# A change to a kernel

A Trainium2 kernel in raw Bass. Each change is traced through the code before it is run; then its result is given, and at the end why.

## The inputs

From the reference program:

~~~python
kernel_name = 'mk_decoder_preln_d1_seqx_r4_80fc40'
~~~

The reference program's inputs, by name, type and shape:

~~~text
x: float32 [8, 256, 512]
ctx_512: float32 [8, 256, 128]
L0_attn_Wq: float32 [512, 512]
L0_attn_Wkv: float32 [512, 256]
L0_attn_Wo: float32 [512, 512]
L0_attn_bo: float32 [512]
L0_ffn_gate_w: float32 [32, 512]
L0_ffn_gate_bias: float32 [32]
L0_ffn_w1: float32 [32, 512, 256]
L0_ffn_w2: float32 [32, 256, 512]
L0_ffn_w3: float32 [32, 512, 256]
L0_ffn_shared_gate: float32 [512, 512]
L0_ffn_shared_up: float32 [512, 512]
L0_ffn_shared_down: float32 [512, 512]
~~~

## The kernel

This version passes the check below. Parts that the changes do not touch are left out, as marked.

~~~python
import numpy as np
import concourse.bass as bass
from concourse import mybir
from contextlib import ExitStack
F32 = mybir.dt.float32
F32R = mybir.dt.float32r
BF16 = mybir.dt.bfloat16
U32 = mybir.dt.uint32
ALU = mybir.AluOpType
ACT = mybir.ActivationFunctionType
AX = mybir.AxisListType
P = 128
B, S, D = 8, 256, 512
N = B * S
NT = N // P
DC = D // P
H, KVH, HD = 16, 4, 32
REP = H // KVH
GLOB = 64
SQ = S - GLOB
XH, XKV, XD = 32, 8, 16
XREP = XH // XKV
NE, TOPK, F, CAP = 32, 4, 256, 128
# ... lines 24 to 27 left out
SPLIT_ROWS = 3 * HD
ALIBI_ROWS = 4
SHIFT_ROWS = 2
XSPLIT_ROWS = 6 * XD
EU = 5
FETCH = 8
RING = 6
XRING = 3
# ... lines 36 to 50 left out
def constants():
# ... lines 52 to 56 left out
    slope = ((2.0 ** -0.5) ** np.arange(1, H + 1)).astype(np.float32)
# ... lines 58 to 61 left out
    wide = np.ones((1, SQ), np.float32)
    q_rows = np.stack([-s_hi[:, None] * wide, -(slope - s_hi)[:, None] * wide, l_hi, lift - l_hi])
    k_rows = np.ones((SHIFT_ROWS + ALIBI_ROWS, 2, KVH, P), np.float32)
# ... lines 65 to 74 left out
    return {"c_masks": masks, "c_mats": mats, "c_qrows": q_rows.astype(np.float32), "c_krows": k_rows,
            "c_small": small, "c_token": token, "c_slots": slots}
def build(nc, x, ctx, wq, wkv, wo, bo, gw, gb, w1, w2, w3, sg, su, sd,
          c_masks, c_mats, c_qrows, c_krows, c_small, c_token, c_slots, out):
# ... lines 79 to 87 left out
    with st:
        xnd = dram("xnd", [N, D])
        slot_table = dram("slot_table", [NE * CAP, 2], U32)
        res = sb("res", [P, RING * 2 * D])
        gw_s = sb("gw_s", [P, DC, NE])
        ident = sb("ident", [P, P])
# ... lines 94 to 103 left out
        bo_s = sb("bo_s", [P, D])
        qs = sb("qs", [P, H, SQ], F32R)
        ks = sb("ks", [P, 2, KVH, P], F32R)
        ARENA = 35328
        arena = sb("arena", [P, ARENA + XRING * DC * S])
        xt3 = arena[:, ARENA:].rearrange("p (b c n) -> p b c n", b=XRING, c=DC)
        top = [0]
        def place(cols, dt=F32):
            a = arena[:, top[0]:top[0] + cols]
            top[0] += cols
            assert top[0] <= ARENA, top[0]
# ... lines 115 to 117 left out
        wq_s = place(DC * D).rearrange("p (c n) -> p c n", c=DC)
        wkv_s = place(DC * 2 * P).rearrange("p (c n) -> p c n", c=DC)
        wo_s = place(DC * D).rearrange("p (c n) -> p c n", c=DC)
        xn1, xn2 = place(2 * D), place(2 * D)
        xt_at = top[0]
        xt = place(DC * S).rearrange("p (c n) -> p c n", c=DC)
# ... lines 124 to 129 left out
        at = place(DC * S).rearrange("p (c n) -> p c n", c=DC)
        xn3 = place(2 * D)
        ox_at = top[0]
        qf = place(DC * SQ).rearrange("p (c n) -> p c n", c=DC)
        qh = place(DC * SQ, dt=F32R).rearrange("p (c n) -> p c n", c=DC)
        ql = place(DC * SQ, dt=F32R).rearrange("p (c n) -> p c n", c=DC)
        ox = arena[:, ox_at:ox_at + XKV * S]
        xr_at = top[0]
        xr = place(DC * S)
        xp = [place(DC * S // 2, dt=BF16) for _ in range(3)]
        kr = place(S)
        kp = [place(S // 2, dt=BF16) for _ in range(3)]
        qxs = place(XH * S // 2, dt=BF16).rearrange("p (h n) -> p h n", h=XH)
        kxs = [place(XKV * S // 2, dt=BF16).rearrange("p (h n) -> p h n", h=XKV) for _ in range(2)]
        vx = place(2 * XKV * 2 * XD).rearrange("p (t h c) -> p t h c", t=2, h=XKV)
        ex_at = top[0]
        ex = [place(512) for _ in range(4)]
# ... lines 147 to 152 stand in the diff
        ht_sh = place(DC * S).rearrange("p (c n) -> p c n", c=DC)
        th_sh = place(S)
        gate_sh, up_sh = place(S), place(S)
        down_sh = arena[:, top[0] - 2 * S:top[0]]
        assert top[0] == ARENA, top[0]
        nxh, nxl = sb("nxh", [XH, S], BF16), sb("nxl", [XH, S], BF16)
        nmx = sb("nmx", [H, SQ])
        nmh, nml = sb("nmh", [H, SQ], F32R), sb("nml", [H, SQ], F32R)
        stats = {n: (sb(f"bnst{n}", [P, 2, 6]), sb(f"mv{n}", [P, 2, 2]), sb(f"rstd{n}", [P, 2])) for n in (1, 2, 3)}
        shift = {n: sb(f"shift{n}", [P, 2]) for n in (1, 3)}
        power = sb("power", [P, 2])
        asum = sb("asum", [P, 2])
        mx = sb("mx", [P, 2 * H])
        mxx = sb("mxx", [P, 2 * XH])
        rd = sb("rd", [P, SQ])
# ... lines 168 to 182 left out
        seen = sb("seen", [P, NE])
# ... lines 184 to 188 left out
        top[0] = 0
        h13, h2 = [], []
        for r in range(EU):
            h13.append(place(2 * DC * F).rearrange("p (a c f) -> p a c f", a=2, c=DC))
            h2.append(place(2 * D).rearrange("p (c n) -> p c n", c=2))
        xgt = [place(D).rearrange("p (c n) -> p c n", c=DC) for r in range(2)]
        th_e = [place(F) for r in range(2)]
        he = [place(F) for r in range(2)]
        hte = [place(2 * P).rearrange("p (c n) -> p c n", c=2) for r in range(2)]
        ye = [place(D) for r in range(2)]
        fetched = [place(D) for r in range(FETCH)]
        assert top[0] <= attention_top
        iw = sb("iw", [P, NE * 2], U32)
        pt, qa, qx, va, vb = ps("pt", 1024), ps("qa", 1024), ps("qx", 1024), ps("va", 512), ps("vb", 512)
        abank = [qa[:, 0:512], qa[:, 512:1024]]
        xbank = [qx[:, 0:512], qx[:, 512:1024]]
        quad = abank + xbank
# ... lines 206 to 212 stand in the diff
            wo_done c_t c_hi c_rem c_mid c_split vx_ready kxs_in n_t n_hi n_rem n_mid n_split
            qxs1_in qxs2_in xs_unit x_max xm_t x_rows xshift_in xst_unit xe_ready xpv_done ox_ready xo_t x2
            xnd_out t3_t xt3_ready g_mm gl_ready g_t th_ready chosen dve iw_in
            pos_t slot_ready sdat_ready init_out sc_out
            sh_gu sh_th sh_free sh_sig sh_ga sh_h sh_down sh_added
            xe_t xe_tr up_done th_done ga_done h_done ht_t ht_ready down_done y_ready""".split()
        s = {n: sem(n) for n in names}
        final_out = [sem(f"final_out{b}") for b in range(B)]
        late_in = {b: sem(f"x{b}_in") for b in range(RING, B)}
        wg_in = [sem(f"wg_in{r}") for r in range(EU)]
# ... lines 223 to 225 left out
        def tile(b, t, n=1):
            at_ = b % RING * (2 * D) + t * D
            return res[:, at_:at_ + n * D]
# ... lines 229 to 256 left out
        def hold(engine, semaphore, count):
            if isinstance(count, int):
# ... lines 259 to 263 left out
            engine.wait_ge(s["const_ready"], 1)
# ... lines 265 to 275 left out
        def query_half(engine, half, m, part):
            engine.dma_start(qxs[m:XSPLIT_ROWS:6, half * XHH:half * XHH + XHH],
                             xp[part][:, half * 2 * S:half * 2 * S + 2 * S]).then_inc(s[f"qxs{half + 1}_in"], 16)
# ... lines 279 to 282 left out
        def _(sp):
            def go(dst, src, signal):
                sp.dma_start(dst, src).then_inc(s[signal], 16)
            rows = x.rearrange("b (u p) d -> p (b u) d", p=P)
            out_rows = out.rearrange("b (u p) d -> p (b u) d", p=P)
            def tokens(b):
                return tile(b, 0, 2).rearrange("p (t d) -> p t d", t=2)
            def expert_in(e):
                r = e % EU
                for a, w in enumerate((w1, w3)):
# ... lines 293 to 315 stand in the diff
                    hold(sp, s["c_t"], k)
                    hold(sp, s["vx_ready"], k)
                    go(ctx_s.rearrange("p (t n) -> p t n", t=2),
                       ctx[bass.ds(k, 1)].rearrange("o (t p) n -> p (o t) n", p=P), "ctx_in")
                    hold(sp, s["k_split"], k + 1)
                    for m, part in enumerate((kh, kl, kh)):
                        for blk, j0 in enumerate((P, GLOB)):
                            go(ks[m:SPLIT_ROWS:3, blk].bitcast(F32), part.bitcast(F32)[:, j0:j0 + P], "ks_in")
# ... lines 324 to 329 stand in the diff
                       xn3.rearrange("p (t d) -> p t d", t=2), "xnd_out")
                if a:
                    sp.wait_ge(s["c_split"], k + 1)
                    if k >= 2:
                        sp.wait_ge(s["xst_unit"], k * XU - XU)
                    for m, part in enumerate((0, 1, 0, 1, 2, 0)):
                        go(kxs[k % 2][m:XSPLIT_ROWS:6], kp[part], "kxs_in")
                if k + 1 in late_in:
                    sp.wait_ge(final_out[k + 1 - RING], 16)
                    sp.dma_start(tokens(k + 1), rows[:, 2 * k + 2:2 * k + 4]).then_inc(late_in[k + 1], 16)
                if k == B:
                    sp.wait_ge(s["n_t"], B)
                    sp.wait_ge(s["vx_ready"], B)
                    for e in range(3):
                        expert_in(e)
                if x:
                    hold(sp, s["x_rows"], k)
                    go(qxs[96:97], nxh[:], "xshift_in")
                    go(qxs[97:98], nxl[:], "xshift_in")
                if a:
                    hold(sp, s["m_rows"], k + 1)
                    go(qs[100:101].bitcast(F32), nmh[:].bitcast(F32), "shift_in")
                    go(qs[101:102].bitcast(F32), nml[:].bitcast(F32), "shift_in")
                    if x:
                        sp.wait_ge(s["xst_unit"], k * XU - XU // 2)
                    for m, part, signal in Q_ROWS:
                        sp.wait_ge(s[signal], k + 1)
                        query_half(sp, 0, m, part)
                    if x:
                        sp.wait_ge(s["xst_unit"], k * XU)
                    for m, part, _ in Q_ROWS[:3]:
                        query_half(sp, 1, m, part)
            sp.wait_ge(s["t3_t"], B * 2)
            sp.wait_ge(s["xnd_out"], B * 16)
            for e in range(3, EU):
                expert_in(e)
            for b in range(POOLED // 6, B):
                sp.wait_ge(s["sh_added"], b * 2 + 2)
                sp.dma_start(out_rows[:, b * 2:b * 2 + 2], tokens(b)).then_inc(final_out[b], 16)
            for e in range(EU, NE):
                sp.wait_ge(s["down_done"], e - EU + 1)
                expert_in(e)
        @block.gpsimd
        def _(pool):
            def norm_scale(n, count):
                pool.wait_ge(s[f"ln{n}_stats"], count)
                nc.gpsimd.tensor_tensor(stats[n][2][:], stats[n][1][:, :, 1], power[:], ALU.pow
                                        ).then_inc(s[f"ln{n}_rstd"], 1)
            def norm_shift(n, count):
# ... lines 379 to 398 stand in the diff
                if up:
                    n = hiddens_before(i)
                    nc.gpsimd.tensor_scalar(th_sh, th_sh, 1.0, None, ALU.add).then_inc(s["sh_sig"], 1)
                    pool.wait_ge(s["sh_sig"], n + 1)
                    nc.gpsimd.tensor_tensor(th_sh, th_sh, gate_sh, ALU.mult).then_inc(s["sh_ga"], 1)
                    pool.wait_ge(s["sh_ga"], n + 1)
                    if m == 0:
                        pool.wait_ge(s["sh_down"], b * 2)
                    nc.gpsimd.tensor_tensor(ht_sh[:, m, :], th_sh, up_sh, ALU.mult).then_inc(s["sh_h"], 1)
                else:
                    nc.gpsimd.tensor_tensor(tile(b, m), tile(b, m), down_sh, ALU.add).then_inc(s["sh_added"], 1)
                    if m == 1:
                        pool.wait_ge(s["sh_added"], b * 2 + 2)
                        pool.dma_start(out.rearrange("b (u p) d -> p (b u) d", p=P)[:, b * 2:b * 2 + 2],
                                       tile(b, 0, 2).rearrange("p (t d) -> p t d", t=2)
                                       ).then_inc(final_out[b], 16)
# ... lines 415 to 420 stand in the diff
                    op.then_inc(s["bo_added"], 1)
                for v in range(XU):
                    for i in pieces_ending(k, v):
                        shared_out(i)
                if n:
                    norm_scale(1, k + 2)
                    norm_shift(1, k + 2)
                if a:
                    norm_scale(2, k + 1)
                if x:
                    norm_scale(3, k)
                    norm_shift(3, k)
                if g:
                    pool.wait_ge(s["slot_ready"], k - 1)
                    if isinstance(k, int) and k == 2:
                        pool.wait_ge(s["init_out"], 16)
                    nc.gpsimd.tensor_copy(sdat[:, :, 0].rearrange("p (t k) -> p t k", t=2),
                                          token[:, bass.ds(k * 2 - 4, 2)].unsqueeze(2).broadcast_to([P, 2, TOPK])
                                          ).then_inc(s["sdat_ready"], 1)
                    hold(pool, s["sdat_ready"], k - 1)
                    for c in range(2 * TOPK):
                        nc.gpsimd.indirect_dma_start(
                            slot_table, bass.IndirectOffsetOnAxis(ap=slot_u[:, c:c + 1], axis=0), sdat[:, c, :], None,
# ... lines 444 to 449 left out
            pool.dma_start(iw[:].rearrange("p (e c) -> p e c", c=2), slot_table.rearrange("(e p) c -> p e c", p=CAP)
# ... lines 451 to 475 left out
        def _(act):
            def copy(dst, src, signal, func=ACT.Copy, **kw):
                nc.scalar.activation(dst, src, func, **kw).then_inc(s[signal], 1)
            def norm_apply(n, b, dst):
                act.wait_ge(s[f"ln{n}_shift"], b + 1)
                for t in range(2):
                    op = nc.scalar.activation(dst[:, t * D:t * D + D], tile(b, t), ACT.Identity,
                                              bias=shift[n][:, t:t + 1], scale=stats[n][2][:, t:t + 1])
                op.then_inc(s[f"xn{n}"], 1)
            def token_sums(b, part=None):
                for p in range(3) if part is None else [part]:
                    if p == 0:
                        act.wait_ge(s["xn1"], b + 1)
                    if p < 2:
                        copy(junk, xn1[:, p * D:p * D + D], "abs_sum", ACT.Abs, accum_out=asum[:, p:p + 1])
# ... lines 491 to 510 stand in the diff
                if up:
                    n = hiddens_before(i)
                    act.wait_ge(s["sh_gu"], n + 1)
                    act.wait_ge(s["sh_h"], n)
                    act.wait_ge(s["sh_added"], downs_before(i))
                    nc.scalar.activation(th_sh, bank[:, 0:S], ACT.Tanh, scale=0.5)
                    nc.scalar.activation(gate_sh, bank[:, 0:S], ACT.Copy, scale=0.5)
                    copy(up_sh, bank[:, S:2 * S], "sh_free")
                else:
                    act.wait_ge(s["sh_down"], downs_before(i) + 1)
                    act.wait_ge(s["sh_h"], hiddens_before(i))
                    act.wait_ge(s["sh_added"], downs_before(i))
                    copy(down_sh, bank, "sh_free")
            def shared_tanh(i):
                if piece(i)[1]:
# ... lines 526 to 528 left out
                    copy(th_sh, bank_of(i)[:, 0:S], "sh_th", ACT.Tanh, scale=0.5)
            @pipelined(act)
            def _(k, a, x, g, n):
                if a:
                    act.wait_ge(s["cw_t"], k + 1)
                    copy(cwb, qa[:, 0:S], "cwb_ready", scale=float(HD) ** -0.5)
                    act.wait_ge(s["k_t"], k + 1)
                    act.wait_ge(s["ks_in"], k * 96)
                    nc.scalar.activation(kh, va[:, 0:S], ACT.Copy)
                    copy(vt, va[:, S:2 * S], "vt_ready")
                    act.wait_ge(s["q_scaled"], k + 1)
                    copy(qh, qf, "q_hi")
                if g:
# ... lines 542 to 545 left out
                    norm_apply(3, k - 2, xn3)
                def third_out(t):
# ... lines 548 to 550 left out
                    copy(xt3[:, (k - 2) % XRING, :, t * P:t * P + P],
                         pt[:, 0:512].rearrange("p (c n) -> p c n", c=DC), "xt3_ready")
                for v in range(XU):
                    if a and v == AT_CONTEXT - 3:
                        act.wait_ge(s["v_t"], k + 1)
                        copy(vs, va[:, 0:3 * P].rearrange("p (s n) -> p s n", s=3), "v_ready")
                    if a and v == AT_CONTEXT + 1:
                        act.wait_ge(s["c_t"], k + 1)
                        copy(kp[0], va[:, 0:S], "c_hi")
                    if a and v == AT_CONTEXT + 3:
                        act.wait_ge(s["c_rem"], k + 1)
                        copy(kp[1], kr, "c_mid")
# ... lines 563 to 566 left out
                    if g and v == AT_LOGITS + DC:
# ... lines 568 to 570 left out
                        copy(gl[:], vb[0:NE, 0:S], "gl_ready")
                    if g and v == AT_LOGITS + DC + 2:
# ... lines 573 to 575 left out
                        copy(sc[:], vb[:, S:S + 2 * NE].rearrange("p (t e) -> p t e", t=2), "th_ready", ACT.Tanh,
# ... lines 577 to 583 left out
                def cross(v):
# ... lines 585 to 587 left out
                    copy(ex[v % 4], xbank[v % 2], "xe_ready", ACT.Exp, scale=float(XD) ** -0.5)
                    if v % 8 == 1 and v > 8:
                        pair_out(v // 8 - 1)
                def pair_out(pair):
                    act.wait_ge(s["xpv_done"], k * XW - XW + pair * 4 + 4)
                    copy(ox[:, pair * 512:pair * 512 + 512], vb[:, :], "ox_ready")
                def tokens_out():
                    act.wait_ge(s["x_t"], k + 2)
                    copy(xt, qa[:].rearrange("p (c n) -> p c n", c=DC), "xt_ready")
# ... lines 597 to 599 left out
                for j in range(AU):
                    if a:
                        act.wait_ge(s["st_unit"], k * AU + j + 1)
                        if j >= 4:
                            act.wait_ge(s["pv_done"], k * KVH + (j - 4) // 2 + 1)
                        copy(e4[j % 4], abank[j % 2], "e_ready", ACT.Exp)
                    if x:
                        cross(LEAD + j)
                if n and not x:
                    norm_apply(1, k + 1, xn1)
                    token_sums(k + 1)
                if x:
                    for v in range(LEAD + AU, XU):
                        cross(v)
                        if n and v == 15:
                            norm_apply(1, k + 1, xn1)
                        if n and v == 16:
                            token_sums(k + 1, 0)
                            token_sums(k + 1, 1)
                        if n and v == 18:
                            token_sums(k + 1, 2)
# ... lines 621 to 631 left out
                if a:
                    act.wait_ge(s["ctx_in"], k * 16 + 16)
                    copy(vx[:, :, :, 0:XD], ctx_s.rearrange("p (t c h) -> p t h c", t=2, h=XKV), "vx_ready")
            def expert_tokens(e):
# ... lines 636 to 638 left out
                copy(xgt[e % 2], pt[:, 0:D].rearrange("p (c n) -> p c n", c=DC), "xe_tr")
# ... lines 640 to 642 left out
            for e in range(NE):
# ... lines 644 to 646 left out
                copy(th_e[e % 2], abank[e % 2][:, 0:F], "th_done", ACT.Tanh, scale=0.5)
# ... lines 648 to 652 left out
                copy(hte[e % 2], va[:, 0:2 * P].rearrange("p (c n) -> p c n", c=2), "ht_ready")
        @block.vector
        def _(dve):
# ... lines 656 to 671 left out
            def norm_apply(n, b, dst):
                _, mv, rstd = stats[n]
                dve.wait_ge(s[f"ln{n}_rstd"], b + 1)
                for t in range(2):
                    by_dim = dst[:, t * D:t * D + D].rearrange("p (c d h) -> p c h d", c=DC, d=XD)
                    op = v_.tensor_scalar(by_dim, tile(b, t).rearrange("p (c h d) -> p c h d", c=DC, d=XD),
                                          mv[:, t, 0:1], rstd[:, t:t + 1], ALU.subtract, ALU.mult)
                op.then_inc(s[f"xn{n}"], 1)
            def token_weights(b):
# ... lines 681 to 683 left out
                for t in range(2):
                    op = v_.tensor_scalar(dg[:, t * P:t * P + P], ident[:], asum[:, t:t + 1], None, ALU.mult)
                op.then_inc(s["diag"], 1)
            def choose():
                link(v_.tensor_scalar(sc[:], sc[:], 0.5, 0.5, ALU.mult, ALU.add))
                link(v_.tensor_tensor(scb[:], sc[:], gb_s[:].unsqueeze(1).broadcast_to([P, 2, NE]), ALU.add))
# ... lines 690 to 694 left out
                other = gs[:].unsqueeze(2).broadcast_to([P, 2, GRP, GRP])
                own = gs[:].unsqueeze(3).broadcast_to([P, 2, GRP, GRP])
                v_.tensor_tensor(gt[:], other, own, ALU.is_gt)
                link(v_.tensor_tensor(eq[:], other, own, ALU.is_equal))
                link(v_.tensor_tensor(eq[:], eq[:], first.unsqueeze(1).broadcast_to([P, 2, GRP, GRP]), ALU.mult))
# ... lines 700 to 703 left out
                link(v_.tensor_tensor(by_group, by_group, sel[:].unsqueeze(3).broadcast_to([P, 2, GRP, EPG]),
# ... lines 705 to 712 left out
                link(v_.tensor_tensor(oh[:], iota.unsqueeze(1).unsqueeze(1).broadcast_to([P, 2, TOPK, NE]),
                                      idf[:].unsqueeze(3).broadcast_to([P, 2, TOPK, NE]), ALU.is_equal))
# ... lines 715 to 717 left out
                link(v_.tensor_tensor(ohs[:], oh[:], sc[:].unsqueeze(2).broadcast_to([P, 2, TOPK, NE]), ALU.mult))
# ... lines 719 to 722 left out
                link(v_.scalar_tensor_tensor(wgt[:], sck[:], 2.0, tot[:].unsqueeze(2).broadcast_to([P, 2, TOPK]),
                                             ALU.mult, ALU.mult))
            def take_slots(k):
# ... lines 726 to 728 left out
                link(v_.tensor_tensor(pos[:], count[:, 0:2 * NE].rearrange("p (t e) -> p t e", t=2),
                                      seen[:].unsqueeze(1).broadcast_to([P, 2, NE]), ALU.add))
                v_.tensor_tensor(seen[:], seen[:], count[:, 2 * NE:3 * NE], ALU.add)
                link(v_.tensor_tensor(ohs[:], oh[:], pos[:].unsqueeze(2).broadcast_to([P, 2, TOPK, NE]), ALU.mult))
                link(v_.reduce_sum(posk[:], ohs[:], AX.X))
                link(v_.tensor_scalar(drop[:], posk[:], CAP - 0.5, 1e6, ALU.is_gt, ALU.mult))
                link(v_.scalar_tensor_tensor(slot[:], idf[:], float(CAP), posk[:], ALU.mult, ALU.add))
                link(v_.tensor_tensor(slot[:], slot[:], drop[:], ALU.add))
                v_.tensor_copy(sdat[:, :, 1].bitcast(F32), wgt[:].rearrange("p t k -> p (t k)"))
                v_.tensor_copy(slot_u[:], slot[:].rearrange("p t k -> p (t k)")).then_inc(s["slot_ready"], 1)
            dve.wait_ge(s["x_in"], 16)
            dve.wait_ge(s["const_ready"], 1)
# ... lines 741 to 746 stand in the diff
                bank = bank_of(i)
                if up:
                    n = hiddens_before(i)
                    dve.wait_ge(s["sh_th"], n - hiddens_before(POOLED) + 1)
                    v_.scalar_tensor_tensor(gate_sh, th_sh, 1.0, bank[:, 0:S], ALU.add, ALU.mult
                                            ).then_inc(s["sh_ga"], 1)
                    dve.wait_ge(s["sh_ga"], n + 1)
                    if m == 0:
                        dve.wait_ge(s["sh_down"], b * 2)
                    v_.scalar_tensor_tensor(ht_sh[:, m, :], gate_sh, 0.5, bank[:, S:2 * S], ALU.mult, ALU.mult
# ... lines 757 to 761 left out
            def _(k, a, x, g, n):
# ... lines 763 to 766 left out
                def queries():
                    dve.wait_ge(s["q_t"], k + 1)
                    dve.wait_ge(s["cwb_ready"], k + 1)
                    v_.tensor_tensor(qf, qa[:].rearrange("p (c n) -> p c n", c=DC)[:, :, 0:SQ],
                                     cwb[:, GLOB:S].unsqueeze(1).broadcast_to([P, DC, SQ]), ALU.mult
# ... lines 772 to 781 left out
                def self_max(u):
                    q, blk = u // 2, u % 2
                    dve.wait_ge(s["s_unit"], k * AU + u + 1)
                    v_.reduce_max(mx[:, blk * H + q * 4:blk * H + q * 4 + 4],
# ... lines 786 to 803 left out
                                self_max(AT_SELF.index(v))
                    dve.wait_ge(s["xm_t"], k)
                    dve.wait_ge(s["xshift_in"], k * 32 - 32)
                    link(v_.tensor_scalar(nxh[:], vb[0:XH, 0:S], -1.0, None, ALU.mult))
                    v_.scalar_tensor_tensor(nxl[:], vb[0:XH, 0:S], -1.0, nxh[:], ALU.mult, ALU.subtract
                                            ).then_inc(s["x_rows"], 1)
                else:
                    if a:
                        queries()
                        queries_low()
# ... lines 814 to 819 stand in the diff
                    dve.wait_ge(s["shift_in"], k * 32)
                    link(v_.tensor_scalar(nmx[:, 0:P], pt[0:H, 0:P], -1.0, None, ALU.mult))
                    link(v_.scalar_tensor_tensor(nmx[:, P - GLOB:P], pt[0:H, 256:256 + GLOB], -1.0,
                                                 nmx[:, P - GLOB:P], ALU.mult, ALU.min))
                    link(v_.tensor_scalar(nmx[:, P:SQ], pt[0:H, 256 + GLOB:256 + P], -1.0, None, ALU.mult))
                    link(v_.tensor_copy(nmh[:], nmx[:]))
                    v_.tensor_tensor(nml[:], nmx[:], nmh[:].bitcast(F32), ALU.subtract).then_inc(s["m_rows"], 1)
                if x and not a:
                    shared_out(POOLED)
                if g:
                    if not x:
# ... lines 831 to 838 left out
                if a:
                    for q in range(KVH):
                        dve.wait_ge(s["pv_done"], k * KVH + q + 1)
# ... lines 842 to 845 left out
                        if n and q == 0:
                            if k == 0:
                                dve.wait_ge(s["x_in"], RING * 16)
# ... lines 849 to 856 left out
                    for t in range(2):
                        dve.wait_ge(s["wo_done"], k * 2 + t + 1)
                        link(v_.tensor_tensor(tile(k, t), tile(k, t), qa[:, t * D:t * D + D], ALU.add))
# ... lines 860 to 862 left out
                    norm_apply(2, k, xn2)
                def cross_out(w):
# ... lines 865 to 869 left out
                    link(v_.tensor_tensor(tmp[:, 0:heads * XD].rearrange("p (h c) -> p h c", c=XD), o[:, :, 0:XD],
                                          rx[:, 0:heads].unsqueeze(2).broadcast_to([P, heads, XD]), ALU.mult))
                    cols = tile(k - 1, w % 2, tiles).rearrange(
                        "p (t d) -> p t d", d=D)[:, :, half * (D // 2):half * (D // 2) + D // 2]
# ... lines 874 to 916 left out
                    weigh_out(e - 1)
            weigh_out(NE - 1)
        @block.tensor
        def _(pe):
            mm, tr = nc.tensor.matmul, nc.tensor.transpose
            def transpose_norm(src, dst, signal, tiles=(0, 1)):
                for t in tiles:
                    for c in range(DC):
                        op = tr(dst[:, c * S + t * P:c * S + t * P + P], src[:, t * D + c * P:t * D + c * P + P],
                                ident[:])
# ... lines 927 to 932 stand in the diff
                b, up, m = piece(i)
                bank = bank_of(i)
                if c == 0:
                    if i == 0:
                        pe.wait_ge(s["shared_in"], 3 * 16)
                    if i >= 1:
                        wait_evicted(pe, i - 1 if i < POOLED else i - 2)
                    if up:
                        pe.wait_ge(s["xt3_ready"], 2 * b + 2)
                    else:
                        pe.wait_ge(s["sh_h"], b * DC + DC)
                if up:
                    w, part = ((sg_s, 0), (su_s, 1))[c // DC]
# ... lines 946 to 949 left out
                else:
                    cols = slice(c // DC * S, c // DC * S + S)
                    op = mm(bank[:, cols], ht_sh[:, c % DC, m * P:m * P + P], sd_s[:, c % DC, cols],
# ... lines 953 to 955 left out
            def shared_piece(i):
# ... lines 957 to 960 left out
                else:
                    wait_evicted(pe, i - 2)
                    pe.wait_ge(s["sh_h"], b * DC + DC)
                    for c in range(DC):
                        op = mm(bank_of(i), ht_sh[:, c, m * P:m * P + P], sd_s[:, c, :], start=c == 0, stop=c == DC - 1)
                    op.then_inc(s["sh_down"], 1)
            @pipelined(pe)
            def _(k, a, x, g, n):
                if a:
                    pe.wait_ge(s["diag"], k + 1)
                    pe.wait_ge(s["xt_ready"], k + 1)
                    for t in range(2):
                        op = mm(qa[:, t * P:t * P + P], ones[:], dg[:, t * P:t * P + P], start=True, stop=True)
                    op.then_inc(s["cw_t"], 1)
# ... lines 975 to 982 stand in the diff
                                    start=c == 0, stop=c == DC - 1)
                    op.then_inc(s["k_t"], 1)
                def third_norm(t):
                    if t == 0:
                        pe.wait_ge(s["xn3"], k - 1)
                        pe.wait_ge(s["x2"], k * 3 - 3)
                    else:
                        pe.wait_ge(s["xt3_ready"], 2 * k - 3)
                    for c in range(DC):
                        op = tr(pt[:, c * P:c * P + P], xn3[:, t * D + c * P:t * D + c * P + P], ident[:])
                    op.then_inc(s["t3_t"], 1)
                def logits(c):
                    if c == 0:
                        pe.wait_ge(s["xt3_ready"], 2 * k - 2)
                        pe.wait_ge(s["ox_ready"], k * 4 - 4)
                    op = mm(vb[0:NE, 0:S], gw_s[:, c, :], xt3[:, (k - 2) % XRING, c, :], start=c == 0,
                            stop=c == DC - 1)
                    if c == DC - 1:
                        op.then_inc(s["g_mm"], 1)
                def logits_back():
                    hold(pe, s["gl_ready"], k - 1)
                    for t in range(2):
                        op = tr(vb[:, S + t * NE:S + t * NE + NE], gl[:, t * P:t * P + P], ident[0:NE, 0:NE])
                    op.then_inc(s["g_t"], 1)
# ... lines 1007 to 1012 stand in the diff
                    if ch == DC - 1:
                        op.then_inc(s["q_t"], 1)
                def values():
                    pe.wait_ge(s["vt_ready"], k + 1)
                    pe.wait_ge(s["k_split"], k + 1)
                    for m, t0 in enumerate((0, P, GLOB)):
                        op = tr(va[:, m * P:m * P + P], vt[:, t0:t0 + P], ident[:])
                    op.then_inc(s["v_t"], 1)
                def context():
                    pe.wait_ge(s["v_ready"], k + 1)
                    pe.wait_ge(s["ctx_in"], k * 16 + 16)
                    for t in range(2):
                        op = tr(va[:, t * P:t * P + P], ctx_s[:, t * P:t * P + P], ident[:])
                    op.then_inc(s["c_t"], 1)
                def self_scores(u):
# ... lines 1028 to 1033 stand in the diff
                    rows = SPLIT_ROWS + ALIBI_ROWS
                    if u >= 2:
                        pe.wait_ge(s["s_max"], k * AU + u - 1)
                    mm(abank[u % 2], identb[:], masks[:, blk, :], start=True, stop=False)
                    for h in range(4):
                        op = mm(abank[u % 2][:, h * P:h * P + P], qs[0:rows, q * 4 + h, blk * GLOB:blk * GLOB + P],
                                ks[0:rows, blk, q, :], start=False, stop=h == 3)
                    op.then_inc(s["s_unit"], 1)
                if x:
                    if a:
                        for ch in range(DC):
                            if AT_QUERY[ch] < 0:
                                queries(ch)
                    if g and not (isinstance(k, int) and k == 2):
# ... lines 1048 to 1050 left out
                    for v in range(XU):
# ... lines 1052 to 1056 left out
                        for h in range(2):
                            op = mm(xbank[v % 2][:, h * S:h * S + S],
                                    qxs[0:XSPLIT_ROWS, query_at(kv * 4 + half * 2 + h), t * P:t * P + P],
                                    kxs[1 - k % 2][0:XSPLIT_ROWS, kv, :], start=True, stop=True)
# ... lines 1061 to 1092 left out
                    for t in range(2):
                        op = tr(vb[0:XH, t * P:t * P + P], mxx[:, t * XH:t * XH + XH], ident[:])
# ... lines 1095 to 1115 left out
                if a:
# ... lines 1117 to 1119 left out
                    tr(pt[0:H, 0:P], mx[:, 0:H], ident[:])
                    tr(pt[0:H, 256:256 + P], mx[:, H:2 * H], ident[:]).then_inc(s["m_t"], 1)
                if x and not a:
                    shared_piece(POOLED)
                def xkeyed(v):
# ... lines 1125 to 1128 left out
                    mm(xbank[v % 2], kxs[1 - k % 2][0:XSPLIT_ROWS + SHIFT_ROWS, kv, t * P:t * P + P],
                       qxs[0:XSPLIT_ROWS + SHIFT_ROWS, h:h + 3:2, :], start=True, stop=True).then_inc(s["xst_unit"], 1)
                def xweigh(w):
# ... lines 1132 to 1135 left out
                    for g4 in range(XREP):
                        at_ = g4 * 32
                        op = mm(vb[at_:at_ + 32, kv % 2 * S:kv % 2 * S + S], vx[:, t, kv, :],
# ... lines 1139 to 1145 left out
                def keyed(u):
# ... lines 1147 to 1149 left out
                    rows = SPLIT_ROWS + ALIBI_ROWS + SHIFT_ROWS
                    mm(abank[u % 2], identb[:], masks[:, 1 - blk, :], start=True, stop=False)
                    mm(abank[u % 2], ks[0:rows, blk, q, :], qs[0:rows, q * 4:q * 4 + 4, blk * GLOB:blk * GLOB + P],
                       start=False, stop=True).then_inc(s["st_unit"], 1)
                def weigh(q):
                    pe.wait_ge(s["e_ready"], k * AU + 2 * q + 2)
                    if q >= 1:
                        pe.wait_ge(s["at_ready"], k * KVH + q)
# ... lines 1158 to 1179 left out
                def project(t):
                    for q in range(DC):
                        op = mm(qa[:, t * D:t * D + D], at[:, q, t * P:t * P + P], wo_s[:, q, :],
                                start=q == 0, stop=q == DC - 1)
                    op.then_inc(s["wo_done"], 1)
                def cross_back(w):
                    half = w // 2
                    pe.wait_ge(s["ox_ready"], k * 4 - 4 + 2 * half + 2)
                    if w == 1:
                        pe.wait_ge(s["x2"], k * 3 - 3 + w)
                    for i, t in enumerate((w,) if w < 2 else (0, 1)):
                        for m in range(4):
                            at_, kv = i * 512 + m * P, half * 4 + m
# ... lines 1193 to 1198 stand in the diff
                        cross(v)
                for j in range(AU):
                    if a:
                        if j == 0:
                            pe.wait_ge(s["shift_in"], k * 32 + 32)
                            pe.wait_ge(s["c_rem"], k + 1)
                        keyed(j)
                    if x:
                        cross(LEAD + j)
                    if a and j % 2 == 0 and j >= 2:
                        weigh(j // 2 - 1)
                done = LEAD + AU
                if x:
                    cross(done)
                if a:
                    weigh(3)
                if x:
                    cross(done + 1)
                    cross(done + 2)
                    cross(done + 3)
# ... lines 1219 to 1224 stand in the diff
                if a:
                    project(1)
                if x:
                    for v in range(done + 5, XU):
                        cross(v)
                        if v == AT_OUT:
                            cross_back(0)
                        elif v == AT_OUT + 6:
                            cross_back(1)
                        if a and v == AT_NORM:
                            pe.wait_ge(s["xn2"], k + 1)
                            transpose_norm(xn2, pt, "n_t")
                        if n and v == AT_FIRST:
                            pe.wait_ge(s["xn1"], k + 2)
                            transpose_norm(xn1, qa, "x_t")
                    xweigh(XW - 1)
                elif a:
                    pe.wait_ge(s["xn2"], k + 1)
                    transpose_norm(xn2, pt, "n_t")
                    pe.wait_ge(s["xn1"], k + 2)
                    transpose_norm(xn1, qa, "x_t")
# ... lines 1246 to 1262 left out
            def bring(e):
# ... lines 1264 to 1266 left out
                rows = fetched[e % FETCH].rearrange("p (n c) -> p c n", c=DC)
                for c in range(DC):
                    op = tr(pt[:, c * P:c * P + P], rows[:, c, :], ident[:])
# ... lines 1270 to 1281 left out
            for e in range(NE):
# ... lines 1283 to 1296 left out
                for c in range(2):
                    op = tr(va[:, c * P:c * P + P], he[e % 2].rearrange("p (n c) -> p c n", c=2)[:, c, :], ident[:])
# ... lines 1299 to 1302 left out
def kernel(**inputs):
# ... lines 1304 to 1311 left out
    wq = given["L0_attn_Wq"].reshape(D, H // DC, DC, HD)
    given["L0_attn_Wq"] = wq.transpose(0, 2, 3, 1).reshape(D, D)
    wk, wv = given["L0_attn_Wkv"][:, :P], given["L0_attn_Wkv"][:, P:]
    wk = wk.reshape(D, KVH, HD).transpose(0, 2, 1).reshape(D, P)
# ... lines 1316 to 1322 left out
    o = nc.dram_tensor("out_0", (B, S, D), _mybir.dt.float32, kind="ExternalOutput").ap()
# ... lines 1324 to 1326 left out
~~~

## The check

Each version is built for the chip and then run in the instruction-level simulator with its race detector on. The run must end, and the outputs must be finite and agree with the reference within bounds. A version can fail by a data race, a semaphore race, a deadlock, NaN or inf, wrong values, a read of memory that it has not written, or a refusal by the build. The simulator fills memory that was never written with NaN and refuses most reads of bytes that still belong to an earlier tile. The race detector takes semaphore waits and drains, with what follows from them, as order. Queue order serves between TensorE's matmuls and transposes, except in the row-tile case below; on another engine it does not order a compute instruction's write after an earlier compute instruction's read, whatever the distance. It also counts as data races, when nothing orders them, two engines on one PSUM bank and 32-partition quadrant, reads included; two matmuls from different row tiles of one tiling mode into one bank and quadrant; and two Pool instructions in which different Q7 cores both read or both write the same 16 partitions, the cores being counted from each operand's start partition. A wait on an engine's compute instruction covers its earlier compute instructions. Most reads of SBUF or PSUM bytes last written under another tensor's name are refused, padding included.

## Change 1, to the kernel above

~~~diff
--- before.py
+++ after.py
@@ -147,6 +147,7 @@
         e4 = [arena[:, a:a + 512] for a in (xt_at, xt_at + 512, xr_at, xr_at + 512)]
         tmp, junk = place(D), place(D)
         attention_top = top[0]
+        sg_at = top[0]
         sg_s = place(DC * D).rearrange("p (c n) -> p c n", c=DC)
         su_s = place(DC * D).rearrange("p (c n) -> p c n", c=DC)
         sd_s = place(DC * D).rearrange("p (c n) -> p c n", c=DC)
@@ -206,7 +207,7 @@
         duo = [qa, qx]
         piece_bank = [pt[:, 512:1024], abank[0], pt[:, 512:1024], va[:, :]]
         xo_bank = [va[:, :], va[:, :], pt[:, :]]
-        names = """const_in const_moved const_ready clear x_in w_in shared_in ctx_in
+        names = """mats_in const_in ident_ready const_moved const_ready clear x_in wkv_in wq_in w_in shared_in ctx_in
             ln1_stats ln2_stats ln3_stats ln1_rstd ln2_rstd ln3_rstd ln1_shift ln3_shift xn1 xn2 xn3 abs_sum diag x_t xt_ready cw_t
             cwb_ready k_t k_split vt_ready v_t v_ready q_t q_scaled q_hi q_split
             bo_added ks_in qs_in s_unit s_max m_t m_rows shift_in st_unit e_ready pv_done at_ready
@@ -293,23 +294,26 @@
                     sp.dma_start(h13[r][:, a], w[e].rearrange("(p c) f -> p c f", c=DC)).then_inc(wg_in[r], 16)
                 sp.dma_start(h2[r], w2[e].rearrange("(p c) d -> p c d", c=2)).then_inc(wg_in[r], 16)
             go(tokens(0), rows[:, 0:2], "x_in")
-            go(xn3[:, 0:2 * P], c_mats, "const_in")
+            go(xn3[:, 0:2 * P], c_mats, "mats_in")
+            go(wkv_s, wkv.rearrange("(c p) n -> p c n", p=P), "wkv_in")
+            go(wq_s, wq.rearrange("(c p) n -> p c n", p=P), "wq_in")
+            go(arena[96:102, ex_at:ex_at + 2 * KVH * P].rearrange("p (a h n) -> p a h n", a=2, h=KVH), c_krows,
+               "const_in")
+            go(arena[96:100, sg_at:sg_at + H * SQ].rearrange("p (h n) -> p h n", h=H), c_qrows, "const_in")
             go(xr[:, 0:1024].rearrange("p (a n) -> p a n", a=2), c_masks, "const_in")
+            go(bo_s[:], bo.rearrange("(o n) -> o n", o=1).broadcast_to([P, D]), "const_in")
             go(small[:], c_small, "const_in")
             go(token[:], c_token, "const_in")
             go(gb_s[:], gb.rearrange("(o n) -> o n", o=1).broadcast_to([P, NE]), "const_in")
-            go(bo_s[:], bo.rearrange("(o n) -> o n", o=1).broadcast_to([P, D]), "const_in")
-            go(arena[96:102, ex_at:ex_at + 2 * KVH * P].rearrange("p (a h n) -> p a h n", a=2, h=KVH), c_krows,
-               "const_in")
-            go(arena[96:100, 0:H * SQ].rearrange("p (h n) -> p h n", h=H), c_qrows, "const_in")
-            sp.wait_ge(s["const_moved"], 1)
-            for dst, src in ((wkv_s, wkv), (wq_s, wq), (wo_s, wo), (gw_s[:], gw)):
-                go(dst, src.rearrange("(c p) n -> p c n", p=P), "w_in")
-            for b in range(1, RING):
-                go(tokens(b), rows[:, 2 * b:2 * b + 2], "x_in")
-            go(slot_table, c_slots, "init_out")
-            for dst, src in ((sg_s, sg), (su_s, su), (sd_s, sd)):
-                go(dst, src.rearrange("(c p) n -> p c n", p=P), "shared_in")
+            def later_loads():
+                for dst, src in ((wo_s, wo), (gw_s[:], gw)):
+                    go(dst, src.rearrange("(c p) n -> p c n", p=P), "w_in")
+                for b in range(1, RING):
+                    go(tokens(b), rows[:, 2 * b:2 * b + 2], "x_in")
+                go(slot_table, c_slots, "init_out")
+                sp.wait_ge(s["const_moved"], 1)
+                for dst, src in ((sg_s, sg), (su_s, su), (sd_s, sd)):
+                    go(dst, src.rearrange("(c p) n -> p c n", p=P), "shared_in")
             @pipelined(sp)
             def _(k, a, x, g, n):
                 if a:
@@ -324,6 +328,8 @@
                     hold(sp, s["q_split"], k + 1)
                     for m, part in enumerate((qh, qh, ql)):
                         go(qs[m:SPLIT_ROWS:3].bitcast(F32), part.bitcast(F32), "qs_in")
+                    if k == 0:
+                        later_loads()
                 if g:
                     hold(sp, s["xn3"], k - 1)
                     go(xnd[bass.ds(k * S - 2 * S, S)].rearrange("(t p) d -> p t d", p=P),
@@ -379,20 +385,19 @@
                 hold(pool, s[f"ln{n}_rstd"], count)
                 nc.gpsimd.tensor_tensor(shift[n][:], shift[n][:], stats[n][2][:], ALU.mult
                                         ).then_inc(s[f"ln{n}_shift"], 1)
+            nc.gpsimd.memset(power[:], -0.5)
             nc.gpsimd.memset(ones[:], 1.0)
             nc.gpsimd.memset(onesb[:], 1.0)
             nc.gpsimd.memset(seen[:], 0.0)
-            nc.gpsimd.memset(vx, 1.0).then_inc(s["clear"], 1)
-            for n, (place_, value) in enumerate(((qxs[96:P], 0.0), (kxs[0][96:P], 0.0), (kxs[0][96:98], 1.0),
-                                                 (kxs[1][96:P], 0.0), (kxs[1][96:98], 1.0))):
-                pool.wait_ge(s["clear"], n + 1)
-                nc.gpsimd.memset(place_, value).then_inc(s["clear"], 1)
-            pool.wait_ge(s["clear"], 6)
-            pool.wait_ge(s["const_moved"], 1)
-            nc.gpsimd.memset(power[:], -0.5).then_inc(s["const_ready"], 1)
+            nc.gpsimd.memset(vx, 1.0).then_inc(s["const_ready"], 1)
             pool.wait_ge(s["const_ready"], 1)
             norm_scale(1, 1)
             norm_shift(1, 1)
+            pool.wait_ge(s["ln1_shift"], 1)
+            for n, (place_, value) in enumerate(((kxs[0][96:P], 0.0), (kxs[0][96:98], 1.0), (kxs[1][96:P], 0.0),
+                                                 (kxs[1][96:98], 1.0))):
+                nc.gpsimd.memset(place_, value).then_inc(s["clear"], 1)
+                pool.wait_ge(s["clear"], n + 1)
             def shared_out(i):
                 b, up, m = piece(i)
                 pool.wait_ge(s["sh_free"], i + 1)
@@ -415,6 +420,8 @@
             @pipelined(pool)
             def _(k, a, x, g, n):
                 if a:
+                    if k == 0:
+                        pool.wait_ge(s["const_moved"], 1)
                     pool.wait_ge(s["xn1"], k + 1)
                     for t in range(2):
                         op = nc.gpsimd.tensor_tensor(tile(k, t), tile(k, t), bo_s[:], ALU.add)
@@ -491,20 +498,21 @@
                         act.wait_ge(s["abs_sum"], b * 3 + p + 1)
                     else:
                         copy(asum[:], asum[:], "abs_sum", ACT.Exp, scale=-1.0)
-            act.wait_ge(s["const_in"], 8 * 16)
-            nc.scalar.activation(ident[:], xn3[:, 0:P], ACT.Copy)
+            act.wait_ge(s["const_ready"], 1)
+            act.wait_ge(s["mats_in"], 16)
+            copy(ident[:], xn3[:, 0:P], "ident_ready")
+            norm_apply(1, 0, xn1)
+            token_sums(0)
+            act.wait_ge(s["x_t"], 1)
+            copy(xt, qa[:].rearrange("p (c n) -> p c n", c=DC), "xt_ready")
+            act.wait_ge(s["const_in"], 7 * 16)
             nc.scalar.activation(identb[:], xn3[:, 0:P], ACT.Copy)
             nc.scalar.activation(trib[:], xn3[:, P:2 * P], ACT.Copy)
             nc.scalar.activation(masks[:], xr[:, 0:1024].rearrange("p (a n) -> p a n", a=2), ACT.Copy)
             nc.scalar.activation(ks[96:102], arena[96:102, ex_at:ex_at + 2 * KVH * P].rearrange(
                 "p (a h n) -> p a h n", a=2, h=KVH), ACT.Copy)
-            nc.scalar.activation(qs[96:100], arena[96:100, 0:H * SQ].rearrange("p (h n) -> p h n", h=H), ACT.Copy
-                                 ).then_inc(s["const_moved"], 1)
-            act.wait_ge(s["const_ready"], 1)
-            norm_apply(1, 0, xn1)
-            token_sums(0)
-            act.wait_ge(s["x_t"], 1)
-            copy(xt, qa[:].rearrange("p (c n) -> p c n", c=DC), "xt_ready")
+            nc.scalar.activation(qs[96:100], arena[96:100, sg_at:sg_at + H * SQ].rearrange("p (h n) -> p h n", h=H),
+                                 ACT.Copy).then_inc(s["const_moved"], 1)
             def shared_copies(i):
                 b, up, m = piece(i)
                 bank = bank_of(i)
@@ -741,6 +749,7 @@
             norm_tile(1, 0, 0)
             link(norm_tile(1, 0, 1))
             norm_stats(1)
+            dve.wait_ge(s["ident_ready"], 1)
             token_weights(0)
             def shared_out(i):
                 b, up, m = piece(i)
@@ -814,6 +823,8 @@
                         context_rem()
                         context_low()
                 if a:
+                    if k == 0:
+                        dve.wait_ge(s["const_moved"], 1)
                     for u in range(len(AT_SELF) if x else 0, AU):
                         self_max(u)
                     dve.wait_ge(s["m_t"], k + 1)
@@ -927,6 +938,7 @@
                 if 1 in tiles:
                     op.then_inc(s[signal], 1)
             pe.wait_ge(s["const_ready"], 1)
+            pe.wait_ge(s["ident_ready"], 1)
             pe.wait_ge(s["xn1"], 1)
             transpose_norm(xn1, qa, "x_t")
             def shared_step(i, c):
@@ -975,8 +987,8 @@
                     pe.wait_ge(s["at_ready"], k * KVH)
                     if g:
                         pe.wait_ge(s["x2"], k * 3 - 4)
-                    if isinstance(k, int) and k == 0:
-                        pe.wait_ge(s["w_in"], 4 * 16)
+                    if k == 0:
+                        pe.wait_ge(s["wkv_in"], 16)
                     for half in range(2):
                         for c in range(DC):
                             op = mm(va[:, half * S:half * S + S], wkv_s[:, c, half * P:half * P + P], xt[:, c, :],
@@ -1007,6 +1019,8 @@
                 def queries(ch):
                     if ch == 0:
                         pe.wait_ge(s["cwb_ready"], k + 1)
+                        if k == 0:
+                            pe.wait_ge(s["wq_in"], 16)
                     for c in range(DC):
                         op = mm(qa[:, ch * S:ch * S + SQ], wq_s[:, c, ch * P:ch * P + P], xt[:, c, GLOB:S],
                                 start=c == 0, stop=c == DC - 1)
@@ -1028,6 +1042,8 @@
                     if u == 0:
                         pe.wait_ge(s["ks_in"], k * 96 + 96)
                         pe.wait_ge(s["qs_in"], k * 48 + 48)
+                        if k == 0:
+                            pe.wait_ge(s["const_moved"], 1)
                         if k in FIRST_PIECE and k > 2:
                             wait_evicted(pe, FIRST_PIECE[k] + 1)
                     q, blk = u // 2, u % 2
@@ -1193,6 +1209,8 @@
                             op = tr(xo_bank[w][:, at_:at_ + P], ox[:, kv * S + t * P:kv * S + t * P + P], ident[:])
                     op.then_inc(s["xo_t"], 1)
                 if x:
+                    if k == 1:
+                        pe.wait_ge(s["clear"], 4)
                     pe.wait_ge(s["xshift_in"], k * 32)
                     pe.wait_ge(s["vx_ready"], k)
                     for v in range(LEAD):
@@ -1219,6 +1237,8 @@
                 if a:
                     pe.wait_ge(s["at_ready"], k * KVH + KVH)
                     pe.wait_ge(s["e_ready"], k * AU + AU)
+                    if k == 0:
+                        pe.wait_ge(s["w_in"], 2 * 16)
                     project(0)
                 if x:
                     cross(done + 4)
~~~

### Trace

1. Hunks in order.
- `sg_at` names the start of `sg_s`.
- New semaphores: `mats_in`, `ident_ready`, `wkv_in`, `wq_in`.
- SP: `wkv_s` and `wq_s` load early on their own semaphores. `c_qrows` is staged at `sg_at` instead of column 0. The other loads move into `later_loads`, and `const_moved` now guards only `sg_s`, `su_s`, `sd_s`.
- SP calls `later_loads()` at k == 0, after the `qs_in` DMAs.
- Pool: `power` is set first, `const_ready` moves to the `vx` memset, the `qxs[96:P]` memset is removed, and the four `kxs` memsets follow `norm_shift(1, 1)`.
- Pool waits on `const_moved` at k == 0.
- ACT: `ident` is copied first, and the constant copies follow the first `xt` copy.
- DVE waits on `ident_ready`, and on `const_moved` before `self_max` at k == 0.
- PE waits on `ident_ready`, `wkv_in`, `wq_in`, `const_moved`, `clear` 4 and `w_in` 32.

2. DMA semaphore counts. `const_in` has krows, qrows, masks, bo, small, token, gb: 7 DMAs, 112, matching `7 * 16`. `mats_in`, `wkv_in` and `wq_in` have one DMA each and are waited at 16. `w_in` has `wo` and `gw`, 32, waited at `2 * 16`; `logits` reads `gw_s` at k = 2, behind that wait on PE. Each wait is the full total.

3. `x_in` is waited at 16 by DVE's prologue. Can a later token load meet that wait instead of `tokens(0)`? `later_loads` follows `hold(sp, s["q_split"], 1)`, which follows DVE's prologue through `xn1`, `x_t` and `q_t`. The loads for b = 1..5 issue only after that wait has passed. The total is 6 × 16 = 96, equal to `RING * 16`.

4. Does `c_qrows` fit at `sg_at`? It needs H × SQ = 16 × 192 = 3072 columns. `sg_s` and `su_s` give 2048 each, so it covers `sg_s` and half of `su_s` on partitions 96 to 99, all inside `arena`. ACT's read carries `const_moved`, and `sp.wait_ge(s["const_moved"], 1)` precedes the `shared_in` DMAs. Columns from 0 now hold only `wq_s` and `wkv_s`, so their early loads overwrite nothing staged.

5. The other staging areas are now read later, so each overwriter needs order after `const_moved`.
- `xn3[:, 0:256]`: overwritten by ACT's `norm_apply(3, 0)` at k = 2, behind `ln3_shift` from Pool, which waited on `const_moved` at k == 0.
- `xr[:, 0:1024]` overlaps `e4[2]`, `e4[3]` (at `xr_at`, `xr_at + 512`). ACT writes these after `st_unit`, which follows PE's `const_moved` wait in `self_scores(0)`.
- DVE's own writes into `xr` (the normed-query remainder) follow `n_t`, which follows `project` at k = 0; the lines themselves are left out.
- `ex_at`, 1024 columns, is `ex[0]`, `ex[1]`, first written in `cross` at k = 1, far behind the same PE wait.

6. Readers of the constants. `identb`, `masks`, `ks[96:102]` and `qs[96:100]` are read by `self_scores` and `keyed`, after PE's new wait. `bo_s` is read by Pool after `const_moved`, which implies `const_in` 112. `token`, `gb_s`, `small` and `trib` are used at k ≥ 2 or in lines left out; DVE holds `const_moved` from k = 0. The `ks_in` DMAs write rows 0 to 95 and the `shift_in` DMAs rows 100 and 101 of `qs`, disjoint from ACT's rows 96 to 99. `ident` is read by DVE and PE after `ident_ready`.

7. Is there a cycle at k = 0? ACT needs `const_in`, whose DMAs SP issues with no wait ahead. `const_moved` therefore comes before any loop work on ACT. SP reaches `later_loads` after `q_split`, which needs `wq_in` only. `w_in` and `x_in` 96 are wanted later than that. No cycle forms.

8. Pool prologue. `power` is written first; `pool.wait_ge(s["const_ready"], 1)` waits on the `vx` memset and so covers the earlier ones before `norm_scale` reads `power`. The `kxs` memsets run with `clear` 1, 2, 3, 4, each waited before the next, so the 1.0 rows follow the 0.0 rows. The first follows `ln1_shift` 1. PE waits for `clear` 4 at k = 1 before `cross`.

9. Are `kxs` rows 96 and up read before that wait? The earlier score matmul at k = 1 reads `kxs[...][0:XSPLIT_ROWS]`, rows 0 to 95 only. The `kxs_in` DMAs write `[m:96:6]`, rows 0 to 95, while the memsets touch rows 96 to 127; the bytes are disjoint.

10. Q7 cores. The Trainium skill, "GPSIMD Engine Reference", says consecutive Pool instructions are no barrier between cores. The last memset is waited at `clear` 4 before later Pool work. The early memsets `power`, `ones`, `onesb`, `seen`, `vx` lie back to back; counted from partition 0, core j serves partitions 16j to 16j+15 in each, provided all start at partition 0. `power` and `seen` are printed as `[P, ...]` and do; the shapes of `ones` and `onesb` are left out. No Pool instruction sits between the kxs memsets without a wait.

11. The removed `qxs[96:P]` memset. Who writes those rows before the first read? `xkeyed` reads `qxs[0:98, h:h + 3:2, :]`. Rows 96 and 97 are written whole by `go(qxs[96:97], nxh[:], "xshift_in")` and `go(qxs[97:98], nxl[:], ...)`: 32 × 256 values each, matching XH × S. PE waits `xshift_in` at k × 32, which is 32 at k = 1 and 256 at k = 8, before `cross`. Rows 98 to 127 are read by no printed line. The pre-pass reads rows 0 to 95 only. The removed memset covered nothing that is read.

12. Waits that went with removed lines. `const_ready` once implied `const_moved` for every engine. ACT's `vx` copy needs the memset: ACT waits `const_ready` first. `ones` is read by PE after `const_ready`. ACT's `copy(cwb, qa...)` follows its `xt` copy of the same bank on one engine, and PE's write of `qa` waits on `xt_ready`, incremented by that copy. DVE's context work before its `const_moved` wait touches `kr` and `kp`, placed after the 1024 columns of `xr` and the `xp` tiles, so the staged masks are untouched. `pe.wait_ge(s["shared_in"], 48)` still guards the shared weights. `init_out` is waited at k == 2.

13. The new `if k == 0` tests compare `k` as `k >= 2` and `k % 2` do in list indexing of `kxs`, which needs a Python integer; the body of `pipelined` is left out.

14. Weighing. No count disagrees, no cycle forms, and every moved read has a writer and an order. The riskiest new access is ACT's late read of the masks staged in `xr[:, 0:1024]` against the `e4[2]`, `e4[3]` writes, closed by `pe.wait_ge(s["const_moved"], 1)` in `self_scores` through `st_unit`. Remaining doubt lies in left-out users of `small` on DVE at k = 0 and in unseen Pool neighbours. The forecast is a pass.

Verdict before the run: it passes the check (chance of passing: 77 in 100).

### Result

The version passed the check. It also gave the right result on a Trainium2 chip.

## Why change 1 passed

A near version failed with a data race:

~~~text
RaceCondition: Serialization hazard (Pool instruction with Q7 core 6 writing SBUF partitions 96-111 then Pool instruction with Q7 core 0 writing SBUF partitions 96-111): the earlier instruction is Pool instruction #12 and engine Pool is only synchronized with Pool instructions through #11 when the current instruction issues; two Q7 cores both reading, or both writing, the same 16 SBUF partitions at the same time can corrupt data and hang the Pool engine (seen on trn2 hardware). Make the Pool engine wait for the earlier instruction's completion before it issues the current one.
Earlier instruction:
[cut]
~~~

From that version to this one:

~~~diff
--- before.py
+++ after.py
@@ -394,4 +394,5 @@
             norm_scale(1, 1)
             norm_shift(1, 1)
+            pool.wait_ge(s["ln1_shift"], 1)
             for n, (place_, value) in enumerate(((kxs[0][96:P], 0.0), (kxs[0][96:98], 1.0), (kxs[1][96:P], 0.0),
                                                  (kxs[1][96:98], 1.0))):
~~~

The weakest place is on Pool, where the change moves the `kxs` memsets behind `norm_shift(1, 1)`. The last instruction of `norm_shift` writes `shift[n][:]`, a `[P, 2]` tile starting at partition 0, so partitions 96-111 fall to core 96 / 16 = 6. The next instruction, the memset of `kxs[0][96:P]`, starts at partition 96. The check counts cores from each operand's start partition, so core 0 writes partitions 96-111. The check's rule makes two Pool instructions a race when different Q7 cores both write the same 16 partitions, whether or not the bytes overlap.

`pool.wait_ge(s["ln1_shift"], 1)` closes it, since that `tensor_tensor` increments `ln1_shift`. The near version lacks only this line, and its message names core 6, then core 0, writing partitions 96-111. The earlier instruction's text is cut; #12 is likely the `shift` write. In the kernel before the change, `pool.wait_ge(s["clear"], n + 1)` preceded each memset and protected the same kind of boundary, there between the `vx` memset and the memset of `qxs[96:P]`.

The message names write against write, and corruption and a hang seen on trn2 hardware. The near version on a chip: not run.

The trace in hindsight. One clause was false: step 7 says that `q_split` needs `wq_in` only. ACT's `q_hi` copy also comes after its wait on `const_in` and its wait on `k_t`, which needs `wkv_in`. SP issues all of these loads with no wait ahead, so the conclusion of step 7, that no cycle forms, holds.

Steps 8 and 10 decided it. Step 8 recorded that the first memset "follows `ln1_shift` 1" but did not say what that wait prevents. Step 10 checked the Q7 cores around the other memsets and skipped this boundary, core 6 against core 0. Step 14 named the `xr` masks as the riskiest access; the near version shows the Pool boundary breaks without its wait.

Steps 5, 6, 10 and 13 rested partly on left-out lines: DVE's `xr` writes, users of `small`, the shapes of `ones` and `onesb`, the body of `pipelined`. The pass settles these doubts, and the removed `qxs[96:P]` memset of step 11, for this check.

To carry over. When a change reorders Pool instructions, compare the start partition of each operand with that of its new neighbours on Pool. Where they differ and the partitions overlap, as with a `[96:P]` slice after a full tile, look for a wait on the earlier instruction's semaphore, even if the tensors are unrelated.
